# A change to a kernel

A Trainium2 kernel in raw Bass. Each change is traced through the code before it is run; then its result is given, and at the end why.

## The kernel

This version passes the check below. Parts that the changes do not touch are left out, as marked.

~~~python
from contextlib import ExitStack
import concourse.bass as bass
from concourse import mybir
F32 = mybir.dt.float32
F32R = mybir.dt.float32r
I32 = mybir.dt.int32
I16 = mybir.dt.int16
ALU = mybir.AluOpType
ACT = mybir.ActivationFunctionType
AX_X = mybir.AxisListType.X
P = 128
EPS = 1e-5
class Pos:
    def __init__(self, k, i=None, step=0):
        self.k, self.i, self.step = k, i, step
    def __add__(self, n):
        return Pos(self.k + n, self.i, self.step)
    def times(self, a, b=0):
        c = a * self.k + b
        return c if self.i is None else self.i * (a * self.step) + c
    def div(self, n):
        assert self.step % n == 0
        return Pos(self.k // n, self.i, self.step // n)
    def mod(self, n):
        assert self.step % n == 0
        return self.k % n
def wait(eng, sem, value):
    if not isinstance(value, int) or value > 0:
        eng.wait_ge(sem, value)
def gnn_moe_kernel(nc, x, src, dst, etype, basis, att, gate_w, root, bias,
                   moe_gate_wT, moe_gate_b, w1T, sb1, rb1, w2T, sb2, rb2, out):
# ... lines 32 to 37 stand in the diff
    FH = w1T.shape[1]
    FC = FH // P
    NT = N // P + 1
    TAIL = N - P
    NG = NT // 2
    assert N % P and NT == 2 * NG + 1 and NT % 8 == 7
    PW = 2 * P
    NPAIR = (E + R * (PW - 1)) // PW
    ET = 2 * NPAIR
    assert NPAIR % 2 == 1
    ER, EC = 125, E // 125
    ISUB = 120 // NB
    BP = NB * ISUB
# ... lines 51 to 68 stand in the diff
    src_rows = nc.dram_tensor("src_rows", (ET, P), I16, kind="Internal").ap()
    w_dram = [nc.dram_tensor(f"w_dram{l}", (R * ISUB, P, H), F32, kind="Internal").ap() for l in range(2)]
    ctx = ExitStack()
    with ctx:
        base = nc.sbuf_base + (-nc.sbuf_base) % 64
        top = [base]
        def place(name, shape, dt=F32, at=None):
            size = 2 if dt == I16 else 4
            for n in shape[1:]:
                size *= n
            if at is None:
                at = top[0]
                top[0] = at + size + (-size) % 32
            return nc.alloc_sbuf_tensor_at(name, shape, dt, offset=at), at + size + (-size) % 32
        def sb(name, shape, dt=F32):
            return place(name, shape, dt)[0]
# ... lines 85 to 87 left out
        before = sb("before", [P, P])
# ... lines 89 to 126 left out
        zeros = sb("zeros", [P, H])
        gw = sb("gw", [P, KC, NE])
# ... lines 129 to 132 left out
        b2 = sb("b2", [P, H])
        b2lo = sb("b2lo", [P, H])
        b2r = sb("b2r", [P, H], F32R)
        lo_row = sb("lo_row", [P, 1])
# ... lines 137 to 144 stand in the diff
        wevac, a4 = place("wevac", [P, 2, 2, H], at=a3)
        th_b, a5 = place("th_b", [P, 2, H], F32R, at=a3)
        tl_b, a6 = place("tl_b", [P, 2, H], F32R, at=a5)
        assert a6 <= a4 and e3 <= a3 <= e4
        late = max(e4, a4)
        top[0] = late
        root2h, root2l = sb("root2h", [P, KC, H], F32R), sb("root2l", [P, KC, H], F32R)
        root2_end = top[0]
        wrh, wrl = sb("wrh", [P, R * ISUB, H], F32R), sb("wrl", [P, R * ISUB, H], F32R)
        m_at = top[0]
# ... lines 155 to 192 stand in the diff
        qnmr = sb("qnmr", [P, 2, QT])
        lg = sb("lg", [P, QT, NE])
        lg2 = sb("lg2", [P, QT, NE])
# ... lines 196 to 199 left out
        pr = sb("pr", [P, QT, NE])
        mx8 = sb("mx8", [P, QT, 8])
        topv = sb("topv", [P, QT, 8])
        rest = sb("rest", [P, QT, NE])
# ... lines 204 to 210 stand in the diff
        def sem(name):
            return ctx.enter_context(nc.semaphore(name))
# ... lines 213 to 218 left out
        s_zero_rows = sem("trash_rows_zeroed")
        s_chain = sem("vector_chain")
# ... lines 221 to 237 left out
        s_tp = sem("transposed")
        s_hi = sem("hi_written")
        s_lo = sem("lo_written")
        s_mm = sem("product_done")
        s_y = sem("y_written")
# ... lines 243 to 248 stand in the diff
        s_gate = sem("gate_logit")
        s_sig = sem("gate_value")
        s_eh = sem("gated_hi")
        s_el = sem("gated_lo")
        s_scat = [sem(f"scattered{j}") for j in range(2)]
        s_bin = [sem(f"basis_loaded{i}") for i in range(2)]
        s_w = sem("w_rows_formed")
# ... lines 256 to 258 left out
        s_wh = sem("w_hi")
        s_wlo = sem("w_lo")
# ... lines 261 to 273 left out
        s_ewh = sem("expert_weights_hi")
        s_ewl = sem("expert_weights_lo")
        s_sm2 = sem("moe_small_loaded")
        s_qs = sem("moe_small_made")
        s_zin = [sem(f"z_loaded{i}") for i in range(4)]
        s_xr = [sem(f"x_loaded{i}") for i in range(2)]
        s_zx = sem("z_plus_x")
# ... lines 281 to 302 left out
        def wait_apart(eng, sem, value):
            wait(eng, sem, value)
# ... lines 305 to 323 stand in the diff
                self.layer = LAYER[phase]
                self.T = t + START[phase]
                self.n = t + NODES_BEFORE[phase]
                self.g = t.div(2)
                self.gg = t.div(2) + (NG + 1) * self.layer
# ... lines 329 to 337 left out
        def scattered(eng, layer):
            for j in range(2):
                eng.wait_ge(s_scat[j], 16 * NPAIR * (layer + 1))
# ... lines 341 to 352 left out
        def walk(eng, phase, step):
            stop = CS
            for t in range(8):
                step(Step(phase, Pos(t)))
            with eng.Fori(1, stop // 8) as i:
                for k in range(8):
# ... lines 359 to 371 stand in the diff
            pairs = table[0:2 * P * NG, :].rearrange("(g p j) d -> g p j d", p=P, j=2)
            if g.i is None:
# ... lines 374 to 379 stand in the diff
            for q in range(4):
                group(Pos(q))
            with eng.Fori(1, NQ // 4 - 1) as i:
# ... lines 383 to 392 left out
        def _(sp):
            def load_pair(phase, g):
                gg = g + (NG + 1) * LAYER[phase]
                tiles = 1 if g.i is None and g.k == NG else 2
                table = x if phase == SA else y1
                sp.dma_start(xin[:, gg.mod(4), 0:tiles, :], pair_rows(table, g, tiles)).then_inc(s_xin[gg.mod(4)], 16)
            def load_basis(layer, c):
                rows = basis[layer].rearrange("b (s i) o -> (b s) i o", s=ISUB)
                sl = slice(4 * c.k, 4 * c.k + 4) if c.i is None else bass.ds(c.times(4), 4)
                cg = c + CS * layer
                for q in (slice(0, BMAIN), slice(BMAIN, BP)):
                    sp.dma_start(basis_t[q, cg.mod(2), :, :], rows[q, sl, :]).then_inc(s_bin[cg.mod(2)], 16)
            def store_w(layer, u):
                ug = u + CS // 2 * layer
                wait(sp, s_wv, ug.times(2, 2))
                rows = w_dram[layer].rearrange("m (u c j) o -> u j m c o", c=2, j=4)
                for j in range(4):
                    if u.i is None:
                        dst_rows = rows[u.k, j]
                    else:
                        dst_rows = rows[bass.ds(u.times(1), 1), j].rearrange("u m c o -> m (u c) o")
                    sp.dma_start(dst_rows, wevac[32 * j:32 * j + R * ISUB, ug.mod(2), :, :]).then_inc(s_wst[ug.mod(2)], 16)
            def step(st):
                if st.phase == SC and st.t.i is None and st.t.k == 0:
                    scattered(sp, 0)
# ... lines 418 to 423 stand in the diff
                    more = st.t.i is not None or st.g.k + 4 <= NG
                    if st.phase == SC and st.t.i is None and st.g.k + 4 == NA // 2:
                        sp.wait_ge(s_late, 16 * LATE_DMAS)
                    if more:
                        if st.phase == SA:
                            wait(sp, s_norm, st.n.times(1, 2))
                        else:
                            wait(sp, s_tp, st.T.times(1, 2))
                        load_pair(st.phase, st.g + 4)
# ... lines 433 to 445 stand in the diff
                        sp.wait_ge(s_mm, C0)
                    rows = slice(4 * first, 4 * last)
                    sp.dma_start(wrl[rows, :, :].bitcast(F32),
                                 w_dram[st.layer].rearrange("m i o -> i m o")[rows]).then_inc(s_wl, 16)
            def store_pair(phase, g):
                gg = g + (NG + 1) * LAYER[phase]
# ... lines 452 to 468 stand in the diff
                sp.dma_start(t[:], a.rearrange("(p c) -> p c", p=ER)).then_inc(s_edges, 16)
            load_pair(SA, Pos(0))
            sp.dma_start(stage0[:], root[0].rearrange("(k p) o -> p k o", p=P)).then_inc(s_root[0], 16)
            for l in range(2):
                sp.dma_start(bias_b[l][:], bias[l].rearrange("(a d) -> a d", a=1).to_broadcast([P, H])).then_inc(s_small, 16)
                for s in range(R):
                    sp.dma_start(gatew[l][:, s, :], gate_w[l][s].rearrange("d a -> a d").to_broadcast([P, H])).then_inc(s_small, 16)
            for g in range(1, 4):
                load_pair(SA, Pos(g))
            for c in range(2):
                load_basis(0, Pos(c))
# ... lines 480 to 488 stand in the diff
            for c in range(1, FC):
                sp.dma_start(b1[:, c:c + 1], rb1[2 * c - 2:2 * c, :].rearrange("e (f a) -> (e f) a", a=1)).then_inc(s_sm2, 16)
            for i in range(3):
                sp.dma_start(b2[i * NR2:i * NR2 + NE, :], rb2).then_inc(s_sm2, 16)
                sp.dma_start(b2[i * NR2 + NE:(i + 1) * NR2, :], sb2).then_inc(s_sm2, 16)
            walk(sp, SA, step)
# ... lines 495 to 500 stand in the diff
            def q_rows(table, q):
                if q.i is None and q.k == NQ - 1:
                    return table[N - QLAST * P:N, :].rearrange("(p j) d -> p j d", j=QLAST)
# ... lines 504 to 514 left out
            def load_z(q):
                n = q_tiles(q)
                wait(sp, s_ost[q.mod(4)], q.div(4).times(16))
                sp.dma_start(zr[:, q.mod(4), 0:n, :], q_rows(z, q)).then_inc(s_zin[q.mod(4)], 16)
            def load_x(q):
                n = q_tiles(q)
                wait(sp, s_zx, q.times(1, -1))
                sp.dma_start(xr[:, q.mod(2), 0:n, :], q_rows(x, q)).then_inc(s_xr[q.mod(2)], 16)
            def store_group(q):
                n = q_tiles(q)
                wait(sp, s_oe, q.times(QT, n))
# ... lines 526 to 537 stand in the diff
                load_group(q + 3)
            walk_groups(sp, group)
# ... lines 540 to 543 left out
        def _(pool):
# ... lines 545 to 629 left out
            pool.dma_start(row_src[:],
                           src_rows.rearrange("(a t) p -> a (t p)", a=1).to_broadcast([P, ET * P])).then_inc(s_srcb, 16)
            def gather(pr):
                for e, t in ((pr.e, 2 * pr.u), (pr.e + 1, 2 * pr.u + 1)):
                    wait(pool, s_xn, e - 5)
                    pool.indirect_dma_start(out=gx[:, e % 6, :], out_offset=None, in_=x if pr.phase == SB else y1,
                                            in_offset=bass.IndirectOffsetOnAxis(ap=dst_slot[:, t:t + 1], axis=0))\
                        .then_inc(s_gx[e % 6], 16)
            def scatter(pr):
# ... lines 639 to 645 stand in the diff
                    wait(pool, s_scat[j], 16 * pr.U)
                for e, t in ((pr.e, 2 * pr.u), (pr.e + 1, 2 * pr.u + 1)):
                    pool.wait_ge(s_msg, e + 1)
# ... lines 649 to 683 left out
            pool.wait_ge(s_y, NT)
            again = P - N % P
            pool.dma_start(y1[TAIL + again:N, :], xn_e[again:P, 0, :], accum_op=ALU.add).then_inc(s_late, 16)
            pool.wait_ge(s_late, 16 * LATE_DMAS)
            for u in range(3):
                gather(Pair(SD, u))
            for u in range(-4, 0):
# ... lines 691 to 696 stand in the diff
                if not missing(q + 2):
                    group_rstd(q + 2)
# ... lines 699 to 703 left out
            def add_x(q):
                n = tiles_of(q)
                wait(pool, s_zin[q.mod(4)], q.div(4).times(16, 16))
# ... lines 707 to 714 stand in the diff
            walk_groups(pool, group)
        @block.scalar
        def _(act):
            act.wait_ge(s_root[0], 16)
            act.activation(root1h[:], stage0[:], ACT.Copy).then_inc(s_rooth, 1)
            def norm(st):
                par, j = st.gg.mod(4), st.t.mod(2)
                wait(act, s_stat, st.gg.times(1, 1))
                if st.phase == SL and st.t.k < NA + 2:
                    wait(act, s_tp, st.t.k - 1)
                else:
                    wait(act, s_tp, st.T.times(1, -1))
                act.activation(xn_a[:, st.t.mod(2), :], xin[:, par, j, :], ACT.Identity,
                               bias=nmr[:, par, j:j + 1], scale=rstd[:, par, j:j + 1]).then_inc(s_norm, 1)
            def hi(st):
# ... lines 730 to 736 stand in the diff
                    wait(act, s_tp, pr.T + b + 1)
                    wait(act, s_mm, pr.T - 2)
                    act.activation(th[pr.own][:, b, :], tpb[(pr.T + b) % 2][:], ACT.Copy).then_inc(s_hi, 1)
            def edge_xn(pr):
                for e in (pr.e, pr.e + 1):
                    s = e % 4
                    wait(act, s_el, e - 3)
# ... lines 744 to 766 left out
            def w_evac(c):
                u = c.div(2)
                wait(act, s_w, c.times(1, 1))
                if c.mod(2) == 0:
                    wait(act, s_wst[u.mod(2)], u.div(2).times(64))
                act.activation(wevac[:, u.mod(2), c.mod(2), :], wb[c.mod(2)][:], ACT.Copy).then_inc(s_wv, 1)
            def w_hi(layer, m):
                act.wait_ge(s_wl, 32 * (layer + 1))
# ... lines 775 to 786 stand in the diff
                    message(Pair(phase, u - 1), 1)
                if a1:
# ... lines 789 to 791 left out
                if a3:
                    edge_xn(a3)
# ... lines 794 to 802 stand in the diff
                if a1:
                    hi(a1)
                if a2 and st.phase == SA:
# ... lines 806 to 809 left out
                if c is not None:
                    w_evac(c)
                if st.t.i is None:
# ... lines 813 to 821 stand in the diff
            norm(Step(SA, Pos(1)))
            hi(Step(SA, Pos(0)))
            walk(act, SA, step)
# ... lines 825 to 827 left out
            message(Pair(SB, NPAIR - 1), 1)
            for st in late_steps:
                if not is_tail(st):
# ... lines 831 to 842 stand in the diff
                wait(act, s_qtp, q.times(KC))
                for j in range(n):
# ... lines 845 to 882 left out
            def group(q):
# ... lines 884 to 894 left out
                if not missing(q + 2):
                    q_norm(q + 2)
# ... lines 897 to 903 stand in the diff
            q_exp(Pos(0))
# ... lines 905 to 908 left out
        def _(pe):
            def product(out_ap, hi_t, lo_t, hi_m, lo_m, ks, start=True, stop=True):
                ks = list(ks)
                for k in ks:
                    for a, b in ((hi_t, hi_m), (lo_t, hi_m), (hi_t, lo_m)):
                        first = start and k == ks[0] and a is hi_t and b is hi_m
                        last = stop and k == ks[-1] and b is lo_m
                        ins = pe.matmul(out_ap, a(k), b(k), start=first, stop=last)
# ... lines 917 to 921 left out
            def transpose(st):
                s = st.T.mod(2)
                wait(pe, s_lo, st.T.times(1, -1))
                if st.layer == 0:
                    wait(pe, s_norm, st.n.times(1, 1))
                    source = xn_a[:, st.t.mod(2), :]
                else:
                    if st.t.mod(2) == 0:
                        wait(pe, s_xin[st.gg.mod(4)], st.gg.div(4).times(16, 16))
                    source = xin[:, st.gg.mod(4), st.t.mod(2), :]
                for k in range(KC):
                    ins = pe.transpose(tpb[s][:, k * P:(k + 1) * P], source[:, k * P:(k + 1) * P], ident[:])
                ins.then_inc(s_tp, 1)
            def edge_turn(pr):
                wait(pe, s_same, 2 * pr.U + 2)
                wait(pe, s_el, pr.e + 2)
                for b in range(2):
                    wait(pe, s_lo, pr.T + b - 1)
                    for k in (2 * b, 2 * b + 1):
                        o = tpb[(pr.T + b) % 2][:, (k % 2) * PW:(k % 2 + 1) * PW]
                        for j in range(2):
                            m = same[:, pr.U % 2, j, :]
                            pe.matmul(o, eh[:, j, k * P:(k + 1) * P], m, start=j == 0, stop=False)
                            ins = pe.matmul(o, el[:, j, k * P:(k + 1) * P], m, start=False, stop=j == 1)
                    ins.then_inc(s_tp, 1)
            def multiply(st):
                s = st.T.mod(2)
# ... lines 949 to 954 stand in the diff
                product(outb[s][:], lambda k: th_a[:, s, k * P:(k + 1) * P], lambda k: tl_a[:, s, k * P:(k + 1) * P],
                        lambda k: rh[:, k, :], lambda k: rl[:, k, :], range(KC)).then_inc(s_mm, 1)
            def edge_multiply(pr):
                wait(pe, s_lo, pr.T + 2)
                r = pe.value_load(rel[0:1, pr.u:pr.u + 1], min_val=0, max_val=R - 1)
                def w(t):
                    return lambda k: t[:, bass.ds(r * ISUB + k, 1), :].rearrange("p m o -> p (m o)")
                for j in range(2):
# ... lines 963 to 969 stand in the diff
            def w_rows(c, layer):
                wait(pe, s_bin[c.mod(2)], c.div(2).times(32, 32))
                wait(pe, s_wv, c.times(1, -1))
                for j in range(4):
                    ins = pe.matmul(wb[c.mod(2)][32 * j:32 * j + 32, :], att_block[layer][:], basis_t[:, c.mod(2), j, :],
                                    start=True, stop=True, tile_position=(0, 32 * j))
                ins.then_inc(s_w, 1)
# ... lines 977 to 1004 left out
            for st in late_steps:
# ... lines 1006 to 1016 stand in the diff
                n = tiles_of(q)
                if k == 0:
                    wait(pe, s_qn, q.times(QT, n))
                wait(pe, s_qtl, q.times(KC, k - 1))
                if k < 2:
                    wait(pe, s_oe, q.times(QT, k - 1 - QT))
                for j in range(n):
                    ins = pe.transpose(tpb[k % 2][:, j * P:(j + 1) * P], tn[:, j, k * P:(k + 1) * P], ident[:])
# ... lines 1025 to 1097 left out
        def _(dve):
            chained = [0]
            def link(ins):
                chained[0] += 1
                ins.then_inc(s_chain, 1)
                dve.wait_ge(s_chain, chained[0])
# ... lines 1104 to 1131 left out
            for l in range(2):
                link(dve.memset(att_block[l][:], 0.0))
                for r in range(R):
                    ins = dve.tensor_scalar(att_block[l][:, r * ISUB:(r + 1) * ISUB], sub_mask[:], att_c[:, l, r:r + 1],
                                            None, ALU.mult)
                link(ins)
            def pair_stats(st):
                par, j = st.gg.mod(4), st.t.mod(2)
                n = 1 if is_tail(st) else 2
                if j == 0:
                    wait(dve, s_xin[par], st.gg.div(4).times(16, 16))
# ... lines 1143 to 1145 left out
                    for i in range(n):
                        dve.bn_aggr(mv[:, par, i, :], bn[:, par, i, :]).then_inc(s_ag, 1)
# ... lines 1148 to 1154 stand in the diff
                    ins = dve.tensor_tensor(tl_a[:, s, :], tpb[s][:], th_a[:, s, :].bitcast(F32), ALU.subtract)
                ins.then_inc(s_lo, 1)
            def edge_turned_lo(pr):
                for b in range(2):
                    wait(dve, s_hi, pr.T + b + 1)
                    dve.tensor_tensor(tl[pr.own][:, b, :], tpb[(pr.T + b) % 2][:], th[pr.own][:, b, :].bitcast(F32),
# ... lines 1161 to 1174 stand in the diff
                    s = e % 4
                    wait(dve, s_gx[e % 6], 16 * (e // 6 + 1))
                    wait(dve, s_xn, e - 3)
# ... lines 1178 to 1204 left out
            def edge_same(pr):
                if pr.U > 1:
                    dve.wait_ge(s_tp, pr.T - 2 if pr.u > 1 else (pr.u + 1) * 2 + B0 + ET - 4)
                rows = row_src[:, pr.u * PW:(pr.u + 1) * PW]
# ... lines 1209 to 1212 left out
            def w_lo(layer, m):
                dve.wait_ge(s_wh, R * ISUB * layer + m + 1)
                dve.tensor_tensor(wrl[:, m, :], wrl[:, m, :].bitcast(F32), wrh[:, m, :].bitcast(F32),
# ... lines 1216 to 1225 stand in the diff
            def find_repeats(first, count):
                for t in range(first, first + count):
# ... lines 1228 to 1258 left out
            def step(st):
# ... lines 1260 to 1271 left out
                if st.t.i is None:
                    if st.phase == SA and st.t.k == 1:
                        dve.wait_ge(s_rooth, 2)
                        dve.tensor_tensor(root2l[:], stage1[:], root2h[:].bitcast(F32), ALU.subtract).then_inc(s_rootl, 1)
                    if st.phase == SA and st.t.k == TURN_AT + 1:
                        dve.wait_ge(s_turned, 1)
                        dve.tensor_copy(src_row16[:], bank[7][0:ET, 0:P]).then_inc(s_row16, 1)
                    if st.phase == SA and st.t.k == REPEATS_AT:
                        dve.wait_ge(s_srcb, 16)
                    if st.phase == SA and REPEATS_AT <= st.t.k < REPEATS_AT + ET // 3:
# ... lines 1282 to 1290 stand in the diff
                pair_stats(Step(SA, Pos(t)))
            dve.wait_ge(s_rooth, 1)
            dve.tensor_tensor(root1l[:], stage0[:], root1h[:].bitcast(F32), ALU.subtract).then_inc(s_rootl, 1)
# ... lines 1294 to 1300 left out
            for st in late_steps:
                if not is_tail(st):
                    lo(Step(SL, st.t + 1))
                y_out(st)
            lo(Step(SC, Pos(0)))
# ... lines 1306 to 1334 stand in the diff
                    if j == 0:
                        wait(dve, s_zx, q.times(1, 1))
                    dve.bn_stats(qbn[:, s, j, :], zr[:, q.mod(4), j, :]).then_inc(s_qbn, 1)
                if done:
                    n = tiles_of(q)
                    wait_apart(dve, s_qbn, q.times(QT, n))
                    for j in range(n):
                        dve.bn_aggr(qmv[:, s, j, :], qbn[:, s, j, :]).then_inc(s_qag, 1)
# ... lines 1343 to 1365 left out
            ROUTER = 14
# ... lines 1367 to 1403 left out
            def group(q):
# ... lines 1405 to 1416 left out
                chain, _ = steps(nxt, ROUTER)
                if not missing(nxt):
                    route_a(nxt, chain)
                q_out(q, 0)
                if not missing(nxt):
# ... lines 1422 to 1433 stand in the diff
            route_a(Pos(0), chain)
            q_stats(Pos(1), range(QT), True)
# ... lines 1436 to 1465 left out
~~~

## The check

Each version is built for the chip and then run in the instruction-level simulator with its race detector on. The run must end, and the outputs must be finite and agree with the reference within bounds. A version can fail by a data race, a semaphore race, a deadlock, NaN or inf, wrong values, a read of memory that it has not written, or a refusal by the build. The simulator fills memory that was never written with NaN and refuses most reads of bytes that still belong to an earlier tile.

## Change 1, to the kernel above

~~~diff
--- before.py
+++ after.py
@@ -32,6 +32,7 @@
     N, H = x.shape
     E = src.shape[0]
     KC = H // P
+    QT = 4
     NB = basis[0].shape[0]
     R = att[0].shape[0]
     NE = rb1.shape[0]
@@ -51,18 +52,18 @@
     BMAIN = BP // 16 * 16
     CS = P // 4
     EARLY = 28
-    TURN_AT, REPEATS_AT, W_SPLIT_AT = 34, 41, 68
+    TURN_AT, REPEATS_AT, W_SPLIT_AT = 34, 42, [68, 64]
     LEADS = {19: -4, 15: -3, 11: -2, 0: -1}
     TRASH = N
     NQ = N // (4 * P) + 1
-    QT = 4
     QLAST = 3
-    LATE = 5
-    NA = NT - LATE
-    assert NA % 2 == 0 and LATE < 8
-    A0, B0, L0, C0, D0 = 0, NA, NA + ET, NT + ET, 2 * NT + ET
-    SA, SB, SL, SC, SD = "A", "B", "late A", "C", "D"
-    NSTORE = [16 * ((NA // 2 + 1) // 2), 16 * (NA // 4)]
+    LATE, LATE2 = 5, 11
+    NA, NC = NT - LATE, NT - LATE2
+    assert NA % 2 == 0 and LATE < 8 and NC % QT == 0
+    A0, B0, L0, C0 = 0, NA, NA + ET, NT + ET
+    D0, E0 = C0 + NC, C0 + NC + ET
+    SA, SB, SL, SC, SD, SE = "A", "B", "late A", "C", "D", "late C"
+    FORMED = [0, 2]
     y1 = nc.dram_tensor("y1", (N + PW, H), F32, kind="Internal").ap()
     z = nc.dram_tensor("z", (N + PW, H), F32, kind="Internal").ap()
     records = nc.dram_tensor("records", (P * ET, 2), I32, kind="Internal").ap()
@@ -137,8 +138,10 @@
         common = top[0]
         w1h, e1 = place("w1h", [P, KC, FH], F32R, at=common)
         w1l, e2 = place("w1l", [P, KC, FH], F32R, at=e1)
-        w2h, e3 = place("w2h", [P, FC, H], F32R, at=e2)
-        w2l, e4 = place("w2l", [P, FC, H], F32R, at=e3)
+        w2l, e3 = place("w2l", [P, FC, H], F32R, at=e2)
+        w2h, e4 = place("w2h", [P, FC, H], F32R, at=e3)
+        stage_w1, _ = place("stage_w1", [P, KC, FH], at=e1)
+        stage_w2, _ = place("stage_w2", [P, FC, H], at=e2)
         root1h, a1 = place("root1h", [P, KC, H], F32R, at=common)
         root1l, a2 = place("root1l", [P, KC, H], F32R, at=a1)
         basis_t, a3 = place("basis_t", [BP, 2, 4, H], at=a2)
@@ -155,38 +158,44 @@
         row_src = sb("row_src", [P, ET * P], I16)
         stage0, s1 = place("stage0", [P, KC, H], at=m_at)
         assert s1 <= top[0]
+        late_out, _ = place("late_out", [P, 2, H], at=m_at)
         xy_at = top[0]
         xin = sb("xin", [P, 4, 2, H])
+        yout_at = top[0]
         yout = sb("yout", [P, 2, 2, H])
-        stage_w1, s3 = place("stage_w1", [P, KC, FH], at=xy_at)
-        stage_w2, s4 = place("stage_w2", [P, FC, H], at=s3)
-        assert s4 <= top[0]
+        xn_at = top[0]
         xn_a = sb("xn_a", [P, 2, H])
         th_a, tl_a = sb("th", [P, 2, H], F32R), sb("tl", [P, 2, H], F32R)
         xe_at = top[0]
         gx = sb("gx", [P, 6, H])
         xn_e = sb("xn_e", [P, 4, H])
+        eh_at = top[0]
         eh, el = sb("eh", [P, 2, H], F32R), sb("el", [P, 2, H], F32R)
+        same_at = top[0]
         same = sb("same", [P, 2, 2, PW], F32R)
         msg = sb("msg", [P, 4, H])
         stage1, s2 = place("stage1", [P, KC, H], at=xe_at)
         assert s2 <= top[0]
+        scratch_at = top[0]
         scratch = sb("scratch", [P, H])
         assert top[0] <= nc.sbuf_usable_end, (top[0], nc.sbuf_usable_end)
         th, tl = (th_a, th_b), (tl_a, tl_b)
-        top[0] = late
-        xr = sb("xr", [P, 2, QT, H])
-        assert top[0] <= root2_end
-        zr = sb("zr", [P, 4, QT, H])
-        tn = sb("tn", [P, QT, H])
-        tth, ttl = sb("tth", [P, 2, KC, QT * P], F32R), sb("ttl", [P, 2, KC, QT * P], F32R)
-        gel = sb("gel", [P, 2, QT * P])
-        gsc = sb("gsc", [P, 2, QT * P])
-        gth, gtl = sb("gth", [P, FC, QT * P], F32R), sb("gtl", [P, FC, QT * P], F32R)
-        cwt = sb("cwt", [P, 2, QT * P], F32R)
+        xr, f1 = place("xr", [P, 2, QT, H], at=xe_at)
+        cwt, f2 = place("cwt", [P, 2, QT * P], F32R, at=f1)
+        tn, f3 = place("tn", [P, QT, H], at=eh_at)
+        zr, f4 = place("zr", [P, 4, QT, H], at=root2_end)
+        tth, f5 = place("tth", [P, 2, KC, QT * P], F32R, at=late)
+        ttl, f6 = place("ttl", [P, 2, KC, QT * P], F32R, at=xy_at)
+        gel, f7 = place("gel", [P, 2, QT * P], at=yout_at)
+        gsc, f8 = place("gsc", [P, 2, QT * P], at=f7)
+        gth, f9 = place("gth", [P, FC, QT * P], F32R, at=m_at)
+        gtl, f10 = place("gtl", [P, FC, QT * P], F32R, at=xn_at)
+        lgt, f11 = place("lgt", [P, QT * P], at=f10)
+        assert f2 <= eh_at and f3 <= same_at and f4 <= m_at and f5 <= root2_end
+        assert f6 <= yout_at and f8 <= xn_at and f9 <= xy_at and f11 <= xe_at
+        top[0] = same_at
         gwp = sb("gwp", [P, KC, P], F32R)
         lgs = sb("lgs", [P, QT, NE])
-        lgt = sb("lgt", [P, QT * P])
         qbn = sb("qbn", [P, 2, QT, 6])
         qmv = sb("qmv", [P, 2, QT, 2])
         qrstd = sb("qrstd", [P, 2, QT])
@@ -204,7 +213,7 @@
         cw = sb("cw", [P, QT, NE])
         cwh = sb("cwh", [P, QT, NE], F32R)
         cw3 = sb("cw3", [P, QT, 3, NR2])
-        assert top[0] <= nc.sbuf_usable_end, (top[0], nc.sbuf_usable_end)
+        assert top[0] <= scratch_at, (top[0], scratch_at)
         bank = [ctx.enter_context(nc.psum_tensor(f"bank{i}", [P, 512], F32)) for i in range(8)]
         tpb, outb, wb, cnt = bank[0:2], bank[2:4], bank[4:6], bank[6]
         downb = [*wb, *tpb]
@@ -243,6 +252,7 @@
         s_msg = sem("message_written")
         s_ystore = [sem(f"y_stored{i}") for i in range(2)]
         s_late = sem("late_rows_added")
+        s_late2 = [sem(f"late_rows_added{i}") for i in range(5)]
         s_gx = [sem(f"gathered{i}") for i in range(6)]
         s_est = sem("edge_stats_known")
         s_xn = sem("edge_rows_normalised")
@@ -305,19 +315,20 @@
             if not isinstance(value, int):
                 eng.sem_inc(s_apart[0 if eng.engine == mybir.EngineType.DVE else 1], 1)
         def phase_of(S):
-            for name, t0, t1 in ((SA, 0, NA), (SL, NA, NT), (SC, 0, NT)):
+            for name, t0, t1 in ((SA, 0, NA), (SL, NA, NT), (SC, 0, NC), (SE, NC, NT)):
                 if START[name] + t0 <= S < START[name] + t1:
                     return name, S - START[name]
             return None, 0
-        START = {SA: A0, SB: B0, SL: L0 - NA, SC: C0, SD: D0}
-        NODES_BEFORE = {SA: 0, SL: 0, SC: NT}
+        START = {SA: A0, SB: B0, SL: L0 - NA, SC: C0, SD: D0, SE: E0 - NC}
+        NODES_BEFORE = {SA: 0, SL: 0, SC: NT, SE: NT}
         PAIRS_BEFORE = {SB: 0, SD: NPAIR}
-        LAYER = {SA: 0, SB: 0, SL: 0, SC: 1, SD: 1}
-        LAST = {SA: NA - 1, SC: NT - 1}
+        LAYER = {SA: 0, SB: 0, SL: 0, SC: 1, SD: 1, SE: 1}
+        LAST = {SA: NA - 1, SC: NC - 1}
+        STORES = [[(n // 2 + 1 - i) // 2 for i in range(2)] for n in (NA, NC)]
         def stored(i, layer):
-            return NSTORE[i] + 16 * (NG + 1) // 2 * layer
+            return 16 * sum(STORES[l][i] for l in range(layer + 1))
         def buffer_free(i, gg):
-            return gg.div(2).times(16, NSTORE[i] - 16 * (NG + 1) // 2 if gg.k > NG else 0)
+            return gg.div(2).times(16, 16 * (STORES[0][i] - (NG + 1) // 2) if gg.k > NG else 0)
         class Step:
             def __init__(self, phase, t):
                 self.phase, self.t = phase, t
@@ -359,13 +370,14 @@
                     step(Step(phase, Pos(k, i, 8)))
             for t in range(stop, LAST[phase] + 1):
                 step(Step(phase, Pos(t)))
-        zero_rows = [(y1, r) for r in range(NA * P, N + PW, P)] + [(z, r) for r in range(N, N + PW, P)]
-        zero_stores = len(zero_rows)
+        zero_rows = [[(y1, r) for r in range(NA * P, N + PW, P)], [(z, r) for r in range(NC * P, N + PW, P)]]
         LATE_DMAS = (LATE + 1) // 2
+        def chunk_end(layer):
+            return 2 * (CS - FORMED[layer])
         def w_step(st):
-            if st.t.mod(2) == 0 or (st.t.i is None and st.t.k >= 2 * CS):
+            if st.phase not in LAST or st.t.mod(2) == 0 or (st.t.i is None and st.t.k >= chunk_end(st.layer)):
                 return None
-            return st.t.div(2) + CS * st.layer
+            return st.t.div(2) + (FORMED[st.layer] + CS * st.layer)
         def pair_rows(table, g, tiles):
             if tiles == 1:
                 return table[TAIL:N, :].rearrange("(p j) d -> p j d", j=1)
@@ -374,6 +386,14 @@
                 return pairs[g.k]
             return pairs[bass.ds(g.times(1), 1)].rearrange("g p j d -> p (g j) d")
         late_steps = [Step(SL, Pos(t)) for t in range(NA, NT)]
+        late2_steps = [Step(SE, Pos(t)) for t in range(NC, NT)]
+        LATE2_PAIRS = range(NC // 2, NG)
+        def late2_buffer(g):
+            k = (g - NC // 2) % 4
+            return (yout[:, k % 2, :, :], k) if k < 2 else ((xn_a, late_out)[k - 2][:, :, :], k)
+        def late2_added(eng):
+            for k in range(5):
+                eng.wait_ge(s_late2[k], 16 * (len(LATE2_PAIRS[k::4]) if k < 4 else 1))
         def is_tail(st):
             return st.t.i is None and st.t.k == NT - 1
         def walk_groups(eng, group):
@@ -418,6 +438,10 @@
                     for g in range(4):
                         sp.wait_ge(s_norm, min(NT, 2 * (NG - 3 + g) + 2))
                         load_pair(SC, Pos(g))
+                    for c in range(FORMED[1]):
+                        sp.wait_ge(s_w, CS + c + 1)
+                        load_basis(1, Pos(c + 2))
+                    store_w(1, Pos(0))
                 j = st.t.mod(2)
                 c = w_step(st)
                 if j == 0:
@@ -433,13 +457,13 @@
                     if (st.t.i is not None or st.t.k > 1):
                         store_pair(st.phase, st.g + (-1))
                 if c is not None:
-                    if st.t.i is not None or st.t.k < 2 * CS - 4:
+                    if st.t.i is not None or st.t.k < chunk_end(st.layer) - 4:
                         wait(sp, s_w, c.times(1, 1))
-                        load_basis(st.layer, st.t.div(2) + 2)
+                        load_basis(st.layer, st.t.div(2) + (FORMED[st.layer] + 2))
                     if st.t.mod(4) == 3:
-                        store_w(st.layer, st.t.div(4))
-                if st.t.i is None and st.t.k in (2 * CS - 3, 2 * CS + 1):
-                    first, last = (0, EARLY) if st.t.k < 2 * CS else (EARLY, CS)
+                        store_w(st.layer, st.t.div(4) + FORMED[st.layer] // 2)
+                if st.t.i is None and st.t.k - chunk_end(st.layer) in (-3, 1):
+                    first, last = (0, EARLY) if st.t.k < chunk_end(st.layer) else (EARLY, CS)
                     for i in range(2):
                         sp.wait_ge(s_wst[i], 64 * (CS // 4 * st.layer + last // 4))
                     if st.layer:
@@ -452,17 +476,17 @@
                 tiles = 1 if g.i is None and g.k == NG else 2
                 n = g.times(2, tiles + NODES_BEFORE[phase])
                 wait(sp, s_y, n)
-                if tiles == 1:
-                    before_gg = gg + (-1)
-                    sp.wait_ge(s_ystore[before_gg.mod(2)], buffer_free(before_gg.mod(2), before_gg) + 16)
                 table = y1 if phase == SA else z
+                assert tiles == 2
                 sp.dma_start(pair_rows(table, g, tiles), yout[:, gg.mod(2), 0:tiles, :]).then_inc(s_ystore[gg.mod(2)], 16)
+            def zero_late_rows(layer):
+                for table, r in zero_rows[layer]:
+                    n = min(P, N + PW - r)
+                    sp.dma_start(table[r:r + n, :], zeros[0:n, :]).then_inc(s_zero_rows, 16)
             def flush_stores(phase):
                 store_pair(phase, Pos(LAST[phase] // 2))
             def load_experts():
                 sp.wait_ge(s_mm, D0)
-                for i in range(2):
-                    sp.wait_ge(s_ystore[i], stored(i, 1))
                 sp.dma_start(stage_w1[:], w1T.rearrange("(k p) f -> p k f", p=P)).then_inc(s_stw, 16)
                 sp.dma_start(stage_w2[:], w2T.rearrange("(c p) d -> p c d", p=P)).then_inc(s_stw, 16)
             for t, a in ((e_type, etype), (e_src, src), (e_dst, dst)):
@@ -480,9 +504,7 @@
             sp.dma_start(stage1[:], root[1].rearrange("(k p) o -> p k o", p=P)).then_inc(s_root[1], 16)
             sp.wait_ge(s_const, 1)
             sp.dma_start(records.rearrange("(p t) c -> p t c", p=P), fill_rec[:]).then_inc(s_fill, 16)
-            for table, r in zero_rows:
-                n = min(P, N + PW - r)
-                sp.dma_start(table[r:r + n, :], zeros[0:n, :]).then_inc(s_zero_rows, 16)
+            zero_late_rows(0)
             sp.dma_start(gw[:], moe_gate_wT.rearrange("(k p) e -> p k e", p=P)).then_inc(s_sm2, 16)
             sp.dma_start(gbias[:], moe_gate_b.rearrange("(a e) -> a e", a=1).to_broadcast([P, NE])).then_inc(s_sm2, 16)
             sp.dma_start(b1[:, 0:1], sb1.rearrange("n (f a) -> (n f) a", a=1)).then_inc(s_sm2, 16)
@@ -495,6 +517,7 @@
             flush_stores(SA)
             for c in range(2):
                 load_basis(1, Pos(c))
+            zero_late_rows(1)
             walk(sp, SC, step)
             flush_stores(SC)
             load_experts()
@@ -526,12 +549,18 @@
                 if n != QT:
                     sp.wait_ge(s_ost[(q.k - 1) % 4], 16 * ((q.k - 1) // 4 + 1))
                 sp.dma_start(q_rows(out, q), zr[:, q.mod(4), 0:n, :]).then_inc(s_ost[q.mod(4)], 16)
+            sp.wait_ge(s_xn, 2 * ET)
+            sp.wait_ge(s_el, 2 * ET)
             for q in range(2):
                 load_x(Pos(q))
+            for g in range(NG - 1, NG + 1):
+                sp.wait_ge(s_tp, Step(SE, Pos(2 * (g - 4) + 1)).T.k + 1)
+                load_pair(SE, Pos(g))
             scattered(sp, 1)
             for q in range(2):
                 load_z(Pos(q))
             load_group(Pos(2))
+            late2_added(sp)
             def group(q):
                 if q.i is not None or q.k > 0:
                     store_group(q + (-1))
@@ -639,7 +668,7 @@
                 if pr.u == 0:
                     if pr.phase == SB:
                         pool.wait_ge(s_sidx, 1)
-                        pool.wait_ge(s_zero_rows, 16 * zero_stores)
+                    pool.wait_ge(s_zero_rows, 16 * sum(len(zero_rows[l]) for l in range(pr.layer + 1)))
                     for i in range(2):
                         pool.wait_ge(s_ystore[i], stored(i, pr.layer))
                 for j in range(2):
@@ -691,6 +720,10 @@
                 ahead(SD, u)
             edges(SD)
             scattered(pool, 1)
+            def add_late2(g):
+                rows, k = late2_buffer(g)
+                pool.wait_ge(s_y, NT + 2 * g + 2)
+                pool.dma_start(pair_rows(z, Pos(g), 2), rows, accum_op=ALU.add).then_inc(s_late2[k], 16)
             def group(q):
                 if not missing(q + 3):
                     add_x(q + 3)
@@ -707,8 +740,14 @@
                 wait(pool, s_xr[q.mod(2)], q.div(2).times(16, 16))
                 zq = zr[:, q.mod(4), 0:n, :]
                 pool.tensor_tensor(zq, zq, xr[:, q.mod(2), 0:n, :], ALU.add).then_inc(s_zx, 1)
+            for g in LATE2_PAIRS[:4]:
+                add_late2(g)
             group_rstd(Pos(0))
             add_x(Pos(1))
+            for g in LATE2_PAIRS[4:]:
+                add_late2(g)
+            pool.wait_ge(s_y, 2 * NT)
+            pool.dma_start(z[TAIL + again:N, :], scratch[again:P, :], accum_op=ALU.add).then_inc(s_late2[4], 16)
             group_rstd(Pos(1))
             pool.wait_ge(s_cw3, 1)
             add_x(Pos(2))
@@ -730,7 +769,7 @@
                 wait(act, s_tp, st.T.times(1, 1))
                 wait(act, s_mm, st.T.times(1, -1))
                 s = st.T.mod(2)
-                f = ACT.Relu if st.phase == SC else ACT.Copy
+                f = ACT.Relu if st.layer else ACT.Copy
                 act.activation(th_a[:, s, :], tpb[s][:], f).then_inc(s_hi, 1)
             def edge_hi(pr):
                 for b in range(2):
@@ -775,12 +814,10 @@
                 act.activation(wrh[:, m, :], wrl[:, m, :].bitcast(F32), ACT.Copy).then_inc(s_wh, 1)
             def expert_hi(n):
                 act.wait_ge(s_stw, 32)
-                if n < FC:
-                    o, i = w1h[:].rearrange("p k f -> p (k f)"), stage_w1[:].rearrange("p k f -> p (k f)")
-                else:
-                    o, i = w2h[:].rearrange("p k f -> p (k f)"), stage_w2[:].rearrange("p k f -> p (k f)")
-                m = n % FC
-                act.activation(o[:, 512 * m:512 * m + 512], i[:, 512 * m:512 * m + 512], ACT.Copy).then_inc(s_ewh, 1)
+                o, i = (w1h, stage_w1) if n < FC else (w2h, stage_w2)
+                m = slice(512 * (n % FC), 512 * (n % FC) + 512)
+                o, i = (t[:].rearrange("p k f -> p (k f)")[:, m] for t in (o, i))
+                act.activation(o, i, ACT.Copy).then_inc(s_ewh, 1)
             def pair_step(phase, u):
                 a1, a2, a3 = (pair_at(phase, u + n) for n in (1, 2, 3))
                 if u > 0:
@@ -794,9 +831,7 @@
                 if u >= 0:
                     message(Pair(phase, u), 0)
                 if phase == SD and u >= NPAIR - 5:
-                    n = 2 * (u - (NPAIR - 5))
-                    expert_hi(n)
-                    expert_hi(n + 1)
+                    expert_hi(u - (NPAIR - 5))
             def step(st):
                 a1, a2 = later(st, 1), later(st, 2)
                 lead = lead_in(st)
@@ -813,9 +848,9 @@
                     if st.phase == SA and st.t.k == 1:
                         act.wait_ge(s_root[1], 16)
                         act.activation(root2h[:], stage1[:], ACT.Copy).then_inc(s_rooth, 1)
-                    if W_SPLIT_AT <= st.t.k < W_SPLIT_AT + R * ISUB // 2:
+                    if 0 <= st.t.k - W_SPLIT_AT[st.layer] < R * ISUB // 2:
                         for m in range(2):
-                            w_hi(st.layer, 2 * (st.t.k - W_SPLIT_AT) + m)
+                            w_hi(st.layer, 2 * (st.t.k - W_SPLIT_AT[st.layer]) + m)
                 if lead:
                     pair_step(*lead)
             norm(Step(SA, Pos(0)))
@@ -831,12 +866,14 @@
                     hi(Step(SL, st.t + 1))
                 if st.t.k + 2 < NT:
                     norm(Step(SL, st.t + 2))
+            for c in range(FORMED[1]):
+                w_evac(Pos(CS + c))
             hi(Step(SC, Pos(0)))
             walk(act, SC, step)
             for u in range(NPAIR):
                 pair_step(SD, u)
+            hi(late2_steps[0])
             message(Pair(SD, NPAIR - 1), 1)
-            scattered(act, 1)
             def q_norm(q):
                 n = tiles_of(q)
                 wait(act, s_qst, q.times(1, 1))
@@ -897,7 +934,13 @@
                 if not missing(nxt):
                     q_exp(nxt)
                     q_weights(nxt)
+            for i in range(LATE2):
+                if i + 1 < LATE2:
+                    hi(late2_steps[i + 1])
+                if i < FC:
+                    expert_hi(FC + i)
             q_norm(Pos(0))
+            late2_added(act)
             for k in range(KC):
                 q_hi(Pos(0), k)
             q_logits(Pos(0))
@@ -949,6 +992,8 @@
                 wait(pe, s_lo, st.T.times(1, 1))
                 if st.phase == SL and st.t.k < NA + 2:
                     pe.wait_ge(s_msg, ET - 1 + st.t.k - NA)
+                elif st.phase == SE and st.t.k < NC + 2:
+                    pe.wait_ge(s_msg, 2 * ET - 1 + st.t.k - NC)
                 else:
                     wait(pe, s_y, st.n.times(1, -1))
                 rh, rl = (root1h, root1l) if st.layer == 0 else (root2h, root2l)
@@ -963,7 +1008,7 @@
                     if pr.u:
                         pe.wait_ge(s_msg, pr.e + j - 1)
                     else:
-                        pe.wait_ge(s_y, (NT + NT if pr.layer else NA) - 1 + j)
+                        pe.wait_ge(s_y, (NT + NC if pr.layer else NA) - 1 + j)
                     def turned(t):
                         return lambda k: t[pr.own][:, k // 2, (k % 2) * PW + j * P:(k % 2) * PW + (j + 1) * P]
                     product(outb[(pr.T + j) % 2][:], turned(th), turned(tl), w(wrh), w(wrl), range(KC)).then_inc(s_mm, 1)
@@ -1006,11 +1051,19 @@
                 if not is_tail(st):
                     transpose(Step(SL, st.t + 1))
                 multiply(st)
+            for c in range(FORMED[1]):
+                w_rows(Pos(CS + c), 1)
             transpose(Step(SC, Pos(0)))
             walk(pe, SC, step)
             for u in range(NPAIR):
                 pair_step(SD, u)
+            transpose(late2_steps[0])
+            for st in late2_steps:
+                if not is_tail(st):
+                    transpose(Step(SE, st.t + 1))
+                multiply(st)
             scattered(pe, 1)
+            pe.wait_ge(s_y, 2 * NT)
             pe.wait_ge(s_ewl, 2 * FC)
             pe.wait_ge(s_qs, 1)
             def q_transpose(q, k):
@@ -1148,7 +1201,7 @@
             def lo(st):
                 wait(dve, s_hi, st.T.times(1, 1))
                 s = st.T.mod(2)
-                if st.phase == SC:
+                if st.layer:
                     ins = dve.scalar_tensor_tensor(out=tl_a[:, s, :], in0=tpb[s][:], scalar=0.0, in1=th_a[:, s, :].bitcast(F32),
                                                    op0=ALU.max, op1=ALU.subtract)
                 else:
@@ -1161,14 +1214,21 @@
                                       ALU.subtract).then_inc(s_lo, 1)
             def y_out(st):
                 wait(dve, s_mm, st.T.times(1, 1))
-                apart = st.phase == SL and is_tail(st)
-                if st.t.mod(2) == 0 and not apart:
+                apart = is_tail(st)
+                if st.phase == SE and st.g.k - 4 in LATE2_PAIRS and not apart:
+                    dve.wait_ge(s_late2[0], 16)
+                elif st.t.mod(2) == 0 and not apart and (st.phase != SE or late2_buffer(st.g.k)[1] < 2):
                     wait(dve, s_ystore[st.gg.mod(2)], buffer_free(st.gg.mod(2), st.gg))
                 if st.t.i is None and st.t.k == 0 and st.phase == SA:
                     dve.wait_ge(s_small, 16 * 2 * (R + 1))
                 if st.t.i is None and st.t.k in (0, 2) and st.phase == SC:
                     dve.wait_ge(s_late, 16 * LATE_DMAS)
-                target = xn_e[:, 0, :] if apart else yout[:, st.gg.mod(2), st.t.mod(2), :]
+                if apart:
+                    target = scratch[:] if st.layer else xn_e[:, 0, :]
+                elif st.phase == SE:
+                    target = late2_buffer(st.g.k)[0][:, st.t.mod(2), :]
+                else:
+                    target = yout[:, st.gg.mod(2), st.t.mod(2), :]
                 dve.tensor_tensor(target, outb[st.T.mod(2)][:], bias_b[st.layer][:], ALU.add).then_inc(s_y, 1)
             def edge_stats(pr):
                 for e in (pr.e, pr.e + 1):
@@ -1216,10 +1276,7 @@
                                   ALU.subtract).then_inc(s_wlo, 1)
             def expert_lo(n):
                 dve.wait_ge(s_ewh, n + 1)
-                if n < FC:
-                    o, i, h = w1l, stage_w1, w1h
-                else:
-                    o, i, h = w2l, stage_w2, w2h
+                o, i, h = (w1l, stage_w1, w1h) if n < FC else (w2l, stage_w2, w2h)
                 m = slice(512 * (n % FC), 512 * (n % FC) + 512)
                 o, i, h = (t[:].rearrange("p k f -> p (k f)")[:, m] for t in (o, i, h))
                 dve.tensor_tensor(o, i, h.bitcast(F32), ALU.subtract).then_inc(s_ewl, 1)
@@ -1282,9 +1339,9 @@
                         find_repeats(3 * (st.t.k - REPEATS_AT), 3)
                     if st.phase == SA and st.t.k == REPEATS_AT + ET // 3:
                         scatter_rows()
-                    if W_SPLIT_AT <= st.t.k < W_SPLIT_AT + R * ISUB // 2:
+                    if 0 <= st.t.k - W_SPLIT_AT[st.layer] < R * ISUB // 2:
                         for m in range(2):
-                            w_lo(st.layer, 2 * (st.t.k - W_SPLIT_AT) + m)
+                            w_lo(st.layer, 2 * (st.t.k - W_SPLIT_AT[st.layer]) + m)
                 if lead:
                     pair_step(*lead)
             for t in range(2):
@@ -1306,29 +1363,26 @@
             walk(dve, SC, step)
             for u in range(NPAIR):
                 pair_step(SD, u)
-            dve.wait_ge(s_mm, D0 + ET)
-            for n in range(FC, 2 * FC):
-                expert_lo(n)
-            dve.wait_ge(s_sm2, 16 * (2 + FC + 6))
-            link(dve.tensor_copy(b2r[:], b2[:]))
-            link(dve.tensor_tensor(b2lo[:], b2[:], b2r[:].bitcast(F32), ALU.subtract))
-            link(dve.tensor_tensor(b2lo[:], b2lo[:], b2r[:].bitcast(F32), ALU.subtract))
-            dve.scalar_tensor_tensor(out=b2r[:], in0=b2lo[:], scalar=lo_row[:, 0:1], in1=b2r[:].bitcast(F32),
-                                     op0=ALU.mult, op1=ALU.add).then_inc(s_chain, 1)
-            chained[0] += 1
-            dve.wait_ge(s_chain, chained[0])
-            scattered(dve, 1)
-            dve.memset(topv[:], -1.0)
-            for k in range(KC):
-                dve.tensor_copy(gwp[:, k, :], zeros[:, 0:P])
-            for i in range(2):
-                ins = dve.tensor_copy(cwt[:, i, :], zeros[:])
-            link(ins)
-            link(dve.tensor_copy(gwp[:, :, 0:NE], gw[:]))
-            dve.tensor_tensor(gwp[:, :, NE:2 * NE], gw[:], gwp[:, :, 0:NE].bitcast(F32), ALU.subtract)
-            dve.memset(cw3[:, :, 0:2, :], 1.0)
-            dve.memset(cw3[:, :, 2, :], 0.0).then_inc(s_qs, 1)
-            dve.wait_ge(s_qs, 1)
+            def bias_rows():
+                dve.wait_ge(s_sm2, 16 * (2 + FC + 6))
+                link(dve.tensor_copy(b2r[:], b2[:]))
+                link(dve.tensor_tensor(b2lo[:], b2[:], b2r[:].bitcast(F32), ALU.subtract))
+                link(dve.tensor_tensor(b2lo[:], b2lo[:], b2r[:].bitcast(F32), ALU.subtract))
+                link(dve.scalar_tensor_tensor(out=b2r[:], in0=b2lo[:], scalar=lo_row[:, 0:1], in1=b2r[:].bitcast(F32),
+                                              op0=ALU.mult, op1=ALU.add))
+            def router_tiles():
+                scattered(dve, 1)
+                dve.memset(topv[:], -1.0)
+                for k in range(KC):
+                    dve.tensor_copy(gwp[:, k, :], zeros[:, 0:P])
+                for i in range(2):
+                    ins = dve.tensor_copy(cwt[:, i, :], zeros[:])
+                link(ins)
+                link(dve.tensor_copy(gwp[:, :, 0:NE], gw[:]))
+                dve.tensor_tensor(gwp[:, :, NE:2 * NE], gw[:], gwp[:, :, 0:NE].bitcast(F32), ALU.subtract)
+                dve.memset(cw3[:, :, 0:2, :], 1.0)
+                dve.memset(cw3[:, :, 2, :], 0.0).then_inc(s_qs, 1)
+                dve.wait_ge(s_qs, 1)
             def q_stats(q, js, done):
                 s = q.mod(2)
                 for j in js:
@@ -1422,12 +1476,28 @@
                     route_b(nxt, chain)
                 for j in range(1, tiles_of(q)):
                     q_out(q, j)
-            dve.wait_ge(s_xr[0], 16)
-            dve.wait_ge(s_zin[0], 16)
-            for j in range(QT):
-                ins = dve.tensor_tensor(zr[:, 0, j, :], zr[:, 0, j, :], xr[:, 0, j, :], ALU.add)
-            ins.then_inc(s_zx, 1)
-            q_stats(Pos(0), range(QT), True)
+            def add_first():
+                dve.wait_ge(s_xr[0], 16)
+                dve.wait_ge(s_zin[0], 16)
+                for j in range(QT):
+                    ins = dve.tensor_tensor(zr[:, 0, j, :], zr[:, 0, j, :], xr[:, 0, j, :], ALU.add)
+                ins.then_inc(s_zx, 1)
+            lo(late2_steps[0])
+            for i, st in enumerate(late2_steps):
+                if not is_tail(st):
+                    lo(Step(SE, st.t + 1))
+                y_out(st)
+                if i < FC:
+                    expert_lo(FC + i)
+                elif i == FC:
+                    bias_rows()
+                elif i == FC + 1:
+                    router_tiles()
+                elif i == FC + 2:
+                    add_first()
+                elif i == FC + 3:
+                    q_stats(Pos(0), range(QT), True)
+            late2_added(dve)
             for k in range(KC):
                 q_lo(Pos(0), k)
             chain, _ = steps(Pos(0), ROUTER)
~~~

### Trace

1. Hunks in order.
- Constants: `QT` moves up; `REPEATS_AT` 42; `W_SPLIT_AT` becomes [68, 64]; `NC = NT - 11`; phase SE with `E0`; `FORMED = [0, 2]`.
- SBUF: w2l/w2h swap; `stage_w1` lies on w1l and `stage_w2` on w2l; `late_out` at m_at; xr, cwt, tn, zr, tth, ttl, gel, gsc, gth, gtl, lgt move onto layer-phase tiles; the small router tiles start at same_at.
- Semaphores: new `s_late2[0..4]`.
- Helpers: `STORES`, `stored`, `buffer_free`, `zero_rows` split by layer, `chunk_end`, `w_step`, `late2_buffer`, `late2_added`.
- SP: early basis loads and `store_w(1, Pos(0))`; weight loads at chunk_end-3 and +1; `zero_late_rows(0)` and `(1)`; load_experts without y-store waits; x loads before SE pair loads.
- Pool: a per-layer `s_zero_rows` wait; `add_late2`; an add from scratch.
- ACT, PE, DVE: SE steps after SD pairs; two w chunks before SC; split expert conversion; router setup inside SE.

2. Shapes. The packing fits H=512, KC=4, FC=5, NT=79 and R=2. Then NG=39, NA=74, NC=68, CS=32. These are inferred, since the input definitions are not printed. In bytes: tth 16384 on root2 16384; zr 32768 on wrh+wrl 32768; ttl 16384 on xin; gel+gsc 8192 on yout; gtl+lgt 12288 on xn_a+th+tl; xr+cwt 20480 on gx+xn_e; tn 8192 on eh+el. The asserts are met with equality. gth needs 10240 within row_src, so ET must be at least 40. The lines for the small tiles are partly left out; 12288 bytes stand between same_at and scratch_at.

3. Are any splits lost when SC ends at t=67? R*ISUB//2 = 4 steps, t=64..67, which just fits. Chunks in SC: t=1 gives c=2, t=33 gives 18, t=59 gives 31. Stores: t=3 gives u=1, t=59 gives u=15. The last basis load at t=55 is local chunk 31. Weight loads come at t=57 and t=61; the first needs 64*15 per parity, and u=13 was stored at t=51. These counts close.

4. y buffers. STORES is [[19,18],[17,17]]. For SE g=34, gg=74: `buffer_free` gives 16*(37+19-20)=16*36, which is 19+17. For g=35: 37+18-20=35, which is 18+17. g=36 uses xn_a, g=37 late_out, and g=38 returns to yout slot 0 after `dve.wait_ge(s_late2[0], 16)`. The second add on that semaphore needs s_y for g=38, so it cannot meet this wait. Final counts are 32,16,16,16,16.

5. Is root2 or xin overwritten while SE uses it? `late2_added(act)` precedes q_hi and `late2_added(dve)` precedes q_lo. The adds need s_y up to 2*NT, hence every product. tn is written by q_norm after all SE `hi` calls, so eh/el reads are past. zr loads follow `scattered(sp, 1)`, after the last use of wrh/wrl.

6. Does w2h overwrite th_b/tl_b (common+32768..40960) too early? ACT runs hi of the second late step first; that waits s_mm >= E0, so every edge product is done. The first SE `hi` waits s_mm >= E0-1 and writes th_a. It is safe if the last pair owns th_b; the odd NPAIR assert suits that, but the `own` line is left out. In-place w1l/w2l conversion is ordered: ACT reads the stage, increments s_ewh, then DVE subtracts.

7. Deadlock in the tail? SP loads x after s_el = 2*ET, while xin already holds g=34..37 from SC. Pairs 38 and 39 wait for transposes of t=69 and 71. `load_x(2)` waits s_zx >= 1, given at DVE i=7, after those loads are issued. Pool issues adds for 34..37 before group_rstd(0), whose statistics come at i=8; y_out of t=76 needs only the first add. PE multiply of t=68 needs s_msg >= 2*ET-1, and ACT issues the last message right after the first `hi`. No cycle is visible.

8. `s_zero_rows`. Formerly all zero stores were issued together and SB waited for the total. Now `zero_late_rows(0)` issues 7 stores (rows 9472 on, N near 10000), total 112. `zero_late_rows(1)` issues 13 stores on the same semaphore, total 320. SB's first scatter waits `16 * sum(len(zero_rows[l]) for l in range(pr.layer + 1))` = 112. Can layer-1 increments meet that wait? SP reaches `zero_late_rows(1)` after `flush_stores(SA)`, which waits s_y >= NA, and two load_basis calls. None of these printed lines waits on s_zero_rows.

9. Does Pool pass its wait before SP issues the second set? The wait stands before Pool's wait on s_ystore, and nothing printed signals from Pool to SP after it and before SP issues the second set; the last SA output does not depend on a scatter. DVE, PE and ACT reach the end of SA without Pool's first scatter. Thus the 13 new increments are unordered with the wait for 112. The DMA page of the Trainium skill says completion is not FIFO per issuing engine and that two in-flight DMAs sharing one semaphore can let a threshold pass before the earlier one has landed. Seven layer-1 completions could replace missing layer-0 ones, after which a scatter-add into y1 would meet an unfinished zero store.

10. Is the same pattern harmless elsewhere? s_wst at 64*7 has u=14 in flight, but `store_w` for u=14 waits for w_evac(28), which itself waited s_wst >= 448. That supplies the missing order. s_ystore in SC is held back by s_late. The zero rows have no such line among those printed. In practice the first set lands long before, so values would probably be right; the detector judges ordering.

11. Weighing. Counts, placements and tail order hold where printed. The one unclosed place is the shared `s_zero_rows`, with an intermediate threshold and later unordered increments; it is met at the start of SB scattering, before every other new phase. Some Pool and SP lines are left out, and the detector might credit the early completions. The forecast is a semaphore race on the wait for 112.

Verdict before the run: it fails with a semaphore race (chance of passing: 39 in 100).

### Result

The version passed the check. It also gave the right result on a Trainium2 chip.

## Why change 1 passed

A near version deadlocked:

~~~text
DeadlockException: Deadlock detected!
simulate(): machine quiescent with 13 timeline(s) still parked — deadlock:
  The program has branches, so an instruction said to be still to come may never run.
  Core 0: DVE is stuck at I-17075 (TensorTensor, kernel.py:1232): y_stored0 (Sem136) is 576 and must be >= 592. Everything found on this core that adds to it has run; SP I-1023 (DMACopy, kernel.py:481) is the last in program order.
[cut]
~~~

From that version to this one:

~~~diff
--- before.py
+++ after.py
@@ -1216,7 +1216,7 @@
                 wait(dve, s_mm, st.T.times(1, 1))
                 apart = is_tail(st)
-                if st.phase == SE and st.t.mod(2) == 0 and st.g.k - 4 in LATE2_PAIRS and not apart:
+                if st.phase == SE and st.g.k - 4 in LATE2_PAIRS and not apart:
                     dve.wait_ge(s_late2[0], 16)
-                elif st.t.mod(2) == 0 and not apart:
+                elif st.t.mod(2) == 0 and not apart and (st.phase != SE or late2_buffer(st.g.k)[1] < 2):
                     wait(dve, s_ystore[st.gg.mod(2)], buffer_free(st.gg.mod(2), st.gg))
                 if st.t.i is None and st.t.k == 0 and st.phase == SA:
~~~

The place that could most easily have broken is the buffer wait in `y_out` for the late second-layer tiles. NT = 79 and NC = 68 are inferred, and the message's values fit them. Layer 0 makes 19 and 18 stores, and the second-layer walk adds 17 and 17. `s_ystore[0]` therefore ends at 16*36 = 576 and `s_ystore[1]` at 16*35 = 560.

The late pairs leave through Pool's adding DMAs and never increment `s_ystore`. Pairs 34 and 35 need 576 and 560, which are exactly met. For pair 36, gg = 76 and `buffer_free` gives 16*(38 + 19 - 20) = 592. The near version's `elif st.t.mod(2) == 0 and not apart:` made that wait. Its message says so: `y_stored0` is 576 and must be >= 592. Pair 37 would have asked `s_ystore[1]` for 576 against 560 (not run).

Pairs 36 and 37 use `xn_a` and `late_out`, so the wait was also needless. The term `late2_buffer(st.g.k)[1] < 2` removes it. Pair 38 reuses `yout` slot 0 behind `dve.wait_ge(s_late2[0], 16)`, given by the add of pair 34. The first changed line only repeats that wait on the odd tile. The rule comes from the code and the message: a wait may ask only for increments that will be issued.

The trace in hindsight. The forecast was wrong at steps 9 and 11. Step 8 only counts the zero stores and raises the question, and its statements fit the printed lines. Steps 9 and 11 took the wait for 112 on `s_zero_rows` as a race because no printed line orders the 13 later stores behind it. The missing order in the printed lines was treated as a finding of the detector, which reported nothing. Which order or rule satisfied it is not shown. The warning in the Trainium skill's DMA page, about two DMAs in flight on one semaphore, still stands; neither the simulator pass nor one right result on the chip refutes it. Step 9 itself noted that the wait is followed by one on `s_ystore`.

Step 4 came close to the real risk. It computed 36 and 35 stores and noted that pair 36 uses `xn_a` and pair 37 `late_out`. It never worked out `buffer_free` for them, 592 and 576, nor quoted `late2_buffer(st.g.k)[1] < 2`. Putting those values beside the store totals shows that this term is what avoids the hang. Its closure of pair 38 was right.

To carry over. When a change moves some tiles to other buffers and another way of storing, compute the old buffer wait's threshold for each moved tile, compare it with the final count of the stores that remain, and find the condition that skips it where it exceeds that count.
